# Pacing of the indirect row gathers on the Pool queue in the attention stream (stream_pool)

A Trainium2 kernel in raw Bass, reviewed for correctness before it was run.

## The reference

~~~python
import numpy as np
import jax
import jax.numpy as jnp
def _softmax(x, axis=-1):
    return jax.nn.softmax(x, axis=axis)
def _gelu(x):
    return jax.nn.gelu(x, approximate=True)
def _silu(x):
    return jax.nn.silu(x)
def _sigmoid(x):
    return jax.nn.sigmoid(x)
def _layernorm(x, axis=-1, eps=1e-05):
    m = jnp.mean(x, axis=axis, keepdims=True)
    v = jnp.var(x, axis=axis, keepdims=True)
    return (x - m) / jnp.sqrt(v + eps)
def _scatter_add(tgt, idx, src, axis=0):
    return tgt.at[idx].add(src)
def _segment_sum(src, seg, n):
    return jax.ops.segment_sum(src, seg, n)
kernel_name = 'mk_gnn_preln_d4_gnn_r32_31e075'
def setup_inputs(seed: int=0):
    np.random.seed(seed)
    _w = jnp.asarray
    def _rec_inputs():
        import jax
        import jax.numpy as jnp
        _gk = jax.random.key(seed)
        x = -0.0003713 + 1 * jax.random.normal(jax.random.fold_in(_gk, 1), (3125, 128), jnp.float32)
        src = jax.random.randint(jax.random.fold_in(_gk, 2), (50000,), 0, 3125, jnp.int32)
        dst = jax.random.randint(jax.random.fold_in(_gk, 3), (50000,), 0, 3125, jnp.int32)
        _o = jnp.argsort(dst, stable=True)
        src = src[_o]
        dst = dst[_o]
        return (x, src, dst)
    x, src, dst = _rec_inputs()
    def _L0_gnn_setup():
        import jax, jax.numpy as jnp
        import numpy as np
        NUM_NODES = 3125
        NUM_EDGES = 50000
        D = 128
        key = jax.random.key(seed)
        k1, k2, k3, k4 = jax.random.split(key, 4)
        x = jax.random.normal(k1, (NUM_NODES, D), dtype=jnp.float32)
        W_lin = jax.random.normal(k2, (D, D), dtype=jnp.float32) * (1.0 / np.sqrt(D))
        W_agg = jax.random.normal(k3, (D, D), dtype=jnp.float32) * (1.0 / np.sqrt(D))
        edge_index = jax.random.randint(k4, (2, NUM_EDGES), 0, NUM_NODES, dtype=jnp.int64)
        return {'x': x, 'W_lin': W_lin, 'W_agg': W_agg, 'edge_index': edge_index}
    _L0_gnn_all = _L0_gnn_setup()
    _L0_gnn_in = {k: v for k, v in _L0_gnn_all.items() if k in ('W_lin', 'W_agg')}
    del _L0_gnn_all
    def _L1_gnn_setup():
        import jax, jax.numpy as jnp
        import numpy as np
        N, E = (50000, 18750)
        IN, H, M, OUT = (128, 256, 256, 128)
        def _sage(x, src, dst, W_l, b_l, W_r, n):
            agg = jax.ops.segment_sum(x[src], dst, num_segments=n)
            deg = jax.ops.segment_sum(jnp.ones((src.shape[0],), x.dtype), dst, num_segments=n)
            agg = agg / jnp.maximum(deg, 1.0)[:, None]
            return agg @ W_l.T + b_l + x @ W_r.T
        key = jax.random.key(seed)
        ks = jax.random.split(key, 20)
        def lin(k, o, i):
            s = 1.0 / np.sqrt(i)
            return jax.random.normal(k, (o, i), jnp.float32) * s
        inp = {'x': jax.random.normal(ks[0], (N, IN), jnp.float32), 'edge_index': jax.random.randint(ks[1], (2, E), 0, N, jnp.int64), 'W_l1': lin(ks[2], H, IN), 'b_l1': jnp.zeros((H,), jnp.float32), 'W_r1': lin(ks[3], H, IN), 'W_l2': lin(ks[4], H, H), 'b_l2': jnp.zeros((H,), jnp.float32), 'W_r2': lin(ks[5], H, H), 'res1_W': lin(ks[6], H, IN), 'res1_b': jnp.zeros((H,), jnp.float32), 'res2_W': lin(ks[7], H, IN), 'res2_b': jnp.zeros((H,), jnp.float32), 'fc1_W': lin(ks[8], M, H), 'fc1_b': jnp.zeros((M,), jnp.float32), 'fc2_W': lin(ks[9], M, M), 'fc2_b': jnp.zeros((M,), jnp.float32), 'fc3_W': lin(ks[10], OUT, M), 'fc3_b': jnp.zeros((OUT,), jnp.float32)}
        return inp
    _L1_gnn_all = _L1_gnn_setup()
    _L1_gnn_in = {k: v for k, v in _L1_gnn_all.items() if k in ('W_l1', 'b_l1', 'W_r1', 'W_l2', 'b_l2', 'W_r2', 'res1_W', 'res1_b', 'res2_W', 'res2_b', 'fc1_W', 'fc1_b', 'fc2_W', 'fc2_b', 'fc3_W', 'fc3_b')}
    del _L1_gnn_all
    def _L2_gnn_setup():
        import jax, jax.numpy as jnp
        import numpy as np
        N = 10000
        E = 20000
        D_IN = 128
        D_OUT = 128
        key = jax.random.key(seed)
        k1, k2, k3, k4, k5, k6, k7 = jax.random.split(key, 7)
        x = jax.random.normal(k1, (N, D_IN), dtype=jnp.float32)
        edge_index = jax.random.randint(k2, (2, E), 0, N, dtype=jnp.int64)
        s = 1.0 / np.sqrt(D_IN)
        W_self = jax.random.uniform(k3, (D_OUT, D_IN), minval=-s, maxval=s, dtype=jnp.float32)
        b_self = jax.random.uniform(k4, (D_OUT,), minval=-s, maxval=s, dtype=jnp.float32)
        W_nei = jax.random.uniform(k5, (D_OUT, D_IN), minval=-s, maxval=s, dtype=jnp.float32)
        b_nei = jax.random.uniform(k6, (D_OUT,), minval=-s, maxval=s, dtype=jnp.float32)
        return {'x': x, 'edge_index': edge_index, 'W_self': W_self, 'b_self': b_self, 'W_nei': W_nei, 'b_nei': b_nei}
    _L2_gnn_all = _L2_gnn_setup()
    _L2_gnn_in = {k: v for k, v in _L2_gnn_all.items() if k in ('W_self', 'b_self', 'W_nei', 'b_nei')}
    del _L2_gnn_all
    def _L3_gnn_setup():
        import jax, jax.numpy as jnp
        import numpy as np
        N = 3125
        E = 50000
        IN_DIM = 128
        OUT_DIM = 128
        H = 4
        HD = OUT_DIM // H
        NEG_SLOPE = 0.2
        EPS_SOFTMAX = 1e-08
        EPS_LN = 1e-05
        def _attention_aggregate(h_proj, sender, receiver, attn_vec, num_nodes):
            h_sender = h_proj[sender]
            h_receiver = h_proj[receiver]
            e = jnp.einsum('ehd,hd->eh', h_sender, attn_vec[:, :HD]) + jnp.einsum('ehd,hd->eh', h_receiver, attn_vec[:, HD:])
            e = jax.nn.leaky_relu(e, NEG_SLOPE)
            e_max = jax.ops.segment_max(e, receiver, num_segments=num_nodes)
            alpha = jnp.exp(e - e_max[receiver])
            alpha_sum = jax.ops.segment_sum(alpha, receiver, num_segments=num_nodes)
            alpha = alpha / (alpha_sum[receiver] + EPS_SOFTMAX)
            msg = h_sender * alpha[..., None]
            return jax.ops.segment_sum(msg, receiver, num_segments=num_nodes)
        key = jax.random.key(seed)
        ks = jax.random.split(key, 6)
        h = jax.random.normal(ks[0], (N, IN_DIM), dtype=jnp.float32)
        edge_index = jax.random.randint(ks[1], (2, E), 0, N, dtype=jnp.int32)
        W = jax.random.normal(ks[2], (IN_DIM, OUT_DIM), dtype=jnp.float32) / np.sqrt(IN_DIM)
        W_self = jax.random.normal(ks[3], (IN_DIM, OUT_DIM), dtype=jnp.float32) / np.sqrt(IN_DIM)
        a_in = jax.random.normal(ks[4], (H, 2 * HD), dtype=jnp.float32) * 0.01
        a_out = jax.random.normal(ks[5], (H, 2 * HD), dtype=jnp.float32) * 0.01
        bias = jnp.zeros((OUT_DIM,), dtype=jnp.float32)
        ln_gamma = jnp.ones((OUT_DIM,), dtype=jnp.float32)
        ln_beta = jnp.zeros((OUT_DIM,), dtype=jnp.float32)
        return {'h': h, 'edge_index': edge_index, 'W': W, 'W_self': W_self, 'a_in': a_in, 'a_out': a_out, 'bias': bias, 'ln_gamma': ln_gamma, 'ln_beta': ln_beta}
    _L3_gnn_all = _L3_gnn_setup()
    _L3_gnn_in = {k: v for k, v in _L3_gnn_all.items() if k in ('W', 'W_self', 'a_in', 'a_out', 'bias', 'ln_gamma', 'ln_beta')}
    del _L3_gnn_all
    return {'x': x, 'src': src, 'dst': dst, 'L0_gnn_W_lin': _L0_gnn_in['W_lin'], 'L0_gnn_W_agg': _L0_gnn_in['W_agg'], 'L1_gnn_W_l1': _L1_gnn_in['W_l1'], 'L1_gnn_b_l1': _L1_gnn_in['b_l1'], 'L1_gnn_W_r1': _L1_gnn_in['W_r1'], 'L1_gnn_W_l2': _L1_gnn_in['W_l2'], 'L1_gnn_b_l2': _L1_gnn_in['b_l2'], 'L1_gnn_W_r2': _L1_gnn_in['W_r2'], 'L1_gnn_res1_W': _L1_gnn_in['res1_W'], 'L1_gnn_res1_b': _L1_gnn_in['res1_b'], 'L1_gnn_res2_W': _L1_gnn_in['res2_W'], 'L1_gnn_res2_b': _L1_gnn_in['res2_b'], 'L1_gnn_fc1_W': _L1_gnn_in['fc1_W'], 'L1_gnn_fc1_b': _L1_gnn_in['fc1_b'], 'L1_gnn_fc2_W': _L1_gnn_in['fc2_W'], 'L1_gnn_fc2_b': _L1_gnn_in['fc2_b'], 'L1_gnn_fc3_W': _L1_gnn_in['fc3_W'], 'L1_gnn_fc3_b': _L1_gnn_in['fc3_b'], 'L2_gnn_W_self': _L2_gnn_in['W_self'], 'L2_gnn_b_self': _L2_gnn_in['b_self'], 'L2_gnn_W_nei': _L2_gnn_in['W_nei'], 'L2_gnn_b_nei': _L2_gnn_in['b_nei'], 'L3_gnn_W': _L3_gnn_in['W'], 'L3_gnn_W_self': _L3_gnn_in['W_self'], 'L3_gnn_a_in': _L3_gnn_in['a_in'], 'L3_gnn_a_out': _L3_gnn_in['a_out'], 'L3_gnn_bias': _L3_gnn_in['bias'], 'L3_gnn_ln_gamma': _L3_gnn_in['ln_gamma'], 'L3_gnn_ln_beta': _L3_gnn_in['ln_beta']}
def reference(x, src, dst, L0_gnn_W_lin, L0_gnn_W_agg, L1_gnn_W_l1, L1_gnn_b_l1, L1_gnn_W_r1, L1_gnn_W_l2, L1_gnn_b_l2, L1_gnn_W_r2, L1_gnn_res1_W, L1_gnn_res1_b, L1_gnn_res2_W, L1_gnn_res2_b, L1_gnn_fc1_W, L1_gnn_fc1_b, L1_gnn_fc2_W, L1_gnn_fc2_b, L1_gnn_fc3_W, L1_gnn_fc3_b, L2_gnn_W_self, L2_gnn_b_self, L2_gnn_W_nei, L2_gnn_b_nei, L3_gnn_W, L3_gnn_W_self, L3_gnn_a_in, L3_gnn_a_out, L3_gnn_bias, L3_gnn_ln_gamma, L3_gnn_ln_beta):
    import jax
    import jax.numpy as jnp
    def _L0_gnn_ref(x, W_lin, W_agg, edge_index):
        import jax, jax.numpy as jnp
        import numpy as np
        NUM_NODES = 3125
        NUM_EDGES = 50000
        D = 128
        row, col = (edge_index[0], edge_index[1])
        num_nodes = x.shape[0]
        msgs = x[row]
        summed = jax.ops.segment_sum(msgs, col, num_segments=num_nodes)
        count = jax.ops.segment_sum(jnp.ones((row.shape[0],), x.dtype), col, num_segments=num_nodes)[:, None]
        agg = summed / jnp.maximum(count, 1.0)
        out = agg @ W_agg.T + x @ W_lin.T
        norm = jnp.linalg.norm(out, axis=-1, keepdims=True)
        return out / jnp.maximum(norm, 1e-12)
    def _L1_gnn_ref(x, edge_index, W_l1, b_l1, W_r1, W_l2, b_l2, W_r2, res1_W, res1_b, res2_W, res2_b, fc1_W, fc1_b, fc2_W, fc2_b, fc3_W, fc3_b):
        import jax, jax.numpy as jnp
        import numpy as np
        N, E = (50000, 18750)
        IN, H, M, OUT = (128, 256, 256, 128)
        def _sage(x, src, dst, W_l, b_l, W_r, n):
            agg = jax.ops.segment_sum(x[src], dst, num_segments=n)
            deg = jax.ops.segment_sum(jnp.ones((src.shape[0],), x.dtype), dst, num_segments=n)
            agg = agg / jnp.maximum(deg, 1.0)[:, None]
            return agg @ W_l.T + b_l + x @ W_r.T
        src, dst = (edge_index[0], edge_index[1])
        n = x.shape[0]
        res1 = x @ res1_W.T + res1_b
        res2 = x @ res2_W.T + res2_b
        h = jax.nn.elu(_sage(x, src, dst, W_l1, b_l1, W_r1, n))
        h = jax.nn.elu(_sage(h, src, dst, W_l2, b_l2, W_r2, n)) + res1
        h = jax.nn.elu(h @ fc1_W.T + fc1_b)
        h = jax.nn.elu(h @ fc2_W.T + fc2_b) + res2
        return jax.nn.softplus(h @ fc3_W.T + fc3_b)
    def _L2_gnn_ref(x, edge_index, W_self, b_self, W_nei, b_nei):
        import jax, jax.numpy as jnp
        import numpy as np
        N = 10000
        E = 20000
        D_IN = 128
        D_OUT = 128
        row, col = (edge_index[0], edge_index[1])
        n = x.shape[0]
        m = x[col]
        summed = jax.ops.segment_sum(m, row, num_segments=n)
        cnt = jax.ops.segment_sum(jnp.ones((m.shape[0],), m.dtype), row, num_segments=n)
        nei = summed / (cnt[:, None] + 1e-12)
        h = x @ W_self.T + b_self + nei @ W_nei.T + b_nei
        return jax.nn.relu(h)
    def _L3_gnn_ref(h, edge_index, W, W_self, a_in, a_out, bias, ln_gamma, ln_beta):
        import jax, jax.numpy as jnp
        import numpy as np
        N = 3125
        E = 50000
        IN_DIM = 128
        OUT_DIM = 128
        H = 4
        HD = OUT_DIM // H
        NEG_SLOPE = 0.2
        EPS_SOFTMAX = 1e-08
        EPS_LN = 1e-05
        def _attention_aggregate(h_proj, sender, receiver, attn_vec, num_nodes):
            h_sender = h_proj[sender]
            h_receiver = h_proj[receiver]
            e = jnp.einsum('ehd,hd->eh', h_sender, attn_vec[:, :HD]) + jnp.einsum('ehd,hd->eh', h_receiver, attn_vec[:, HD:])
            e = jax.nn.leaky_relu(e, NEG_SLOPE)
            e_max = jax.ops.segment_max(e, receiver, num_segments=num_nodes)
            alpha = jnp.exp(e - e_max[receiver])
            alpha_sum = jax.ops.segment_sum(alpha, receiver, num_segments=num_nodes)
            alpha = alpha / (alpha_sum[receiver] + EPS_SOFTMAX)
            msg = h_sender * alpha[..., None]
            return jax.ops.segment_sum(msg, receiver, num_segments=num_nodes)
        n = h.shape[0]
        h_proj = (h @ W).reshape(n, H, HD)
        h_self = h @ W_self
        src, dst = (edge_index[0], edge_index[1])
        h_in = _attention_aggregate(h_proj, src, dst, a_in, n)
        h_out = _attention_aggregate(h_proj, dst, src, a_out, n)
        combined = h_self + h_in.reshape(n, -1) + h_out.reshape(n, -1) + bias
        mean = combined.mean(axis=-1, keepdims=True)
        var = combined.var(axis=-1, keepdims=True)
        normed = (combined - mean) * jax.lax.rsqrt(var + EPS_LN)
        return normed * ln_gamma + ln_beta
    edge_index = jnp.stack([src, dst])
    h = jnp.maximum(_layernorm(x, axis=-1), 0.0)
    x = x + _L0_gnn_ref(h, L0_gnn_W_lin, L0_gnn_W_agg, edge_index)
    h = jnp.maximum(_layernorm(x, axis=-1), 0.0)
    x = x + _L1_gnn_ref(h, edge_index, L1_gnn_W_l1, L1_gnn_b_l1, L1_gnn_W_r1, L1_gnn_W_l2, L1_gnn_b_l2, L1_gnn_W_r2, L1_gnn_res1_W, L1_gnn_res1_b, L1_gnn_res2_W, L1_gnn_res2_b, L1_gnn_fc1_W, L1_gnn_fc1_b, L1_gnn_fc2_W, L1_gnn_fc2_b, L1_gnn_fc3_W, L1_gnn_fc3_b)
    h = jnp.maximum(_layernorm(x, axis=-1), 0.0)
    x = x + _L2_gnn_ref(h, edge_index, L2_gnn_W_self, L2_gnn_b_self, L2_gnn_W_nei, L2_gnn_b_nei)
    h = jnp.maximum(_layernorm(x, axis=-1), 0.0)
    x = x + _L3_gnn_ref(h, edge_index, L3_gnn_W, L3_gnn_W_self, L3_gnn_a_in, L3_gnn_a_out, L3_gnn_bias, L3_gnn_ln_gamma, L3_gnn_ln_beta)
    return x
_drawn_inputs = setup_inputs
def setup_inputs(seed=0):
    import zlib
    import numpy as np
    out = dict(_drawn_inputs(seed))
    spreads = {'L1_gnn_b_l1': (0.0, 0.272),
     'L1_gnn_b_l2': (0.0, 0.284),
     'L1_gnn_res1_b': (0.0, 0.1),
     'L1_gnn_res2_b': (0.0, 0.1),
     'L1_gnn_fc1_b': (0.0, 0.304),
     'L1_gnn_fc2_b': (0.0, 0.1),
     'L1_gnn_fc3_b': (0.0, 0.1),
     'L3_gnn_bias': (0.0, 0.1),
     'L3_gnn_ln_gamma': (1.0, 0.2),
     'L3_gnn_ln_beta': (0.0, 0.1)}
    factors = {'L3_gnn_a_in': 30.098, 'L3_gnn_a_out': 31.387}
    for name, (base, spread) in spreads.items():
        noise = np.random.default_rng([zlib.crc32(name.encode()), seed]).standard_normal(out[name].shape)
        drawn = base * np.exp(spread * noise) if base else spread * noise
        out[name] = jnp.asarray(drawn.astype(out[name].dtype))
    for name, factor in factors.items():
        out[name] = (out[name] * factor).astype(out[name].dtype)
    return out
~~~

## The kernel before

This version passed the check below.

Parts that the change does not touch are left out, as marked.

~~~python
from contextlib import ExitStack
import numpy as np
import concourse.bass as bass
from concourse import mybir
F32 = mybir.dt.float32
F16 = mybir.dt.float16
BF16 = mybir.dt.bfloat16
I32 = mybir.dt.int32
ALU = mybir.AluOpType
ACT = mybir.ActivationFunctionType
AX_X = mybir.AxisListType.X
P = 128
N_NODES, N_EDGES, D = 3125, 50000, 128
TILES = -(-N_NODES // P)
NP_ = TILES * P
TAIL = N_NODES - (TILES - 1) * P
EP = 125
EC = N_EDGES // EP
GROUP = 8
SLOTS = 2 * GROUP
LAP = 4
BANDS = 2
BW = NP_ // BANDS
BQ = 4
CELLS = TILES * BANDS
BUCKETS = (TILES, CELLS)
# ... lines 27 to 29 left out
CH = tuple(chunk_bound(b) for b in BUCKETS)
CHUNKS = max(CH)
ST = tuple(c // SLOTS for c in CH)
GR = tuple(c // GROUP for c in CH)
LP = tuple(c // (GROUP * LAP) for c in CH)
SB = (0, ST[0])
GB = (0, GR[0])
CB = (0, CH[0])
LB = (0, LP[0])
AHEAD_OH, AHEAD_T = 3, 2
RING = 3
HALVES = 2 * RING
BLK = 400
NBLK = NP_ // BLK
HEADS, HD = 4, 32
H1 = 256
SC = 4 * HEADS
SPLIT = 3
ROW_ATT = D + SPLIT * HEADS
RING1 = 3
NEG_BIG = -float(2.0 ** 100)
BANK = 512
DEG_COL = NP_
LAST = BUCKETS[0] - 1
C_ID, C_TRI, C_TRII, C_IOTA, C_ONE, C_PID = 0, 128, 256, 384, 384 + CHUNKS, 384 + CHUNKS + 128
C_PICK = C_PID + 1
C_ALL = C_PICK + HEADS * P
BASE = 8
SIGNS = SPLIT * HEADS + 2 * BASE + BASE // 2
_W = [("L0_lin", D), ("L0_agg", D), ("l1", H1), ("r1", H1), ("l2", 2 * H1), ("r2", 2 * H1), ("res1", H1),
      ("res2", H1), ("fc1", 2 * H1), ("fc2", 2 * H1), ("fc3", 2 * D), ("L2_self", D), ("L2_nei", D),
      ("L3_W", D), ("L3_self", D), ("L3_WT", D)]
W_AT = {}
# ... lines 63 to 66 left out
W_ALL = _at
BCOL = {"b_l1": 0, "b_l2": 2, "res1": 4, "res2": 6, "fc1": 8, "fc2": 10}
B_ALL = 12
ROW = {"fc3": 0, "L2_self": 1, "L2_nei": 2, "L3_bias": 3, "gamma": 4, "beta": 5}
ROWS = 6
# ... lines 72 to 78 left out
def gnn_kernel(nc, edges, x_in, consts, steps, weights, bias_cols, bias_rows, attn, out):
    with ExitStack() as ctx:
        def sb(name, shape, dt=F32):
            return ctx.enter_context(nc.sbuf_tensor(name, shape, dt))
        def sem(name):
            return ctx.enter_context(nc.semaphore(name))
        def dram(name, shape, dt=F32):
            return nc.dram_tensor(name, shape, dt, kind="Internal").ap()
        PS = ctx.enter_context(nc.psum_tensor("PS", [P, 8 * BANK], F32))
# ... lines 88 to 96 left out
        W = sb("W", [P, W_ALL])
# ... lines 98 to 123 left out
        ACT_COLS = 3
# ... lines 125 to 139 left out
        narrow = three(view(16000, SPLIT * NP_ // 2))
        wide = (three(view(19200, SPLIT * NP_ // 2)),
                [a.bitcast(BF16).rearrange("p (t f) -> p t f", t=TILES)
                 for a in (h_flat[:, 0:NP_ // 2], h_flat[:, NP_ // 2:NP_], view(16000, NP_ // 2))])
        rest2 = view(2 * NP_, 2 * NP_).rearrange("p (c n) -> p c n", c=2)
        strips = [view(24000 + s * NP_ // 2, NP_ // 2).bitcast(F16) for s in range(RING)]
        halves = [view(24000 + s * BW // 2, BW // 2).bitcast(F16) for s in range(HALVES)]
        place_at = ((0, 5000, 10000, 20800, 22000, 22200, 22648), (0, 10000, 20000, 21600, 22800, 24800, 25248))
        steps_h = view(26400, BW // 2).bitcast(F16)
        tabs = view(27200, CHUNKS + CELLS, 1).bitcast(I32)
        cell_turn, cell_end = tabs[:, 0:CHUNKS], tabs[:, CHUNKS:CHUNKS + CELLS]
        sort_v = view(23200, 4 * EC, EP).rearrange("p (a b) -> p a b", a=4)
        addr = view(28800, EC, EP).bitcast(I32)
        packed = view(28800 + EC, EC, EP).bitcast(I32)
        back_i = view(28512, CH[0]).bitcast(I32)
        A0 = [view(g * U0 * CHUNKS // 2, U0 * CHUNKS // 2, EP).bitcast(F16).rearrange("p (j c) -> p j c", j=U0)
              for g in range(4)]
        B0 = view(3584, 16 * P, EP).bitcast(F16).rearrange("p (g j k c) -> p g j k c", g=4, j=U0, k=2)
        eq0 = view(5632, 8 * P, EP).bitcast(F16).rearrange("p (g j c) -> p g j c", g=4, j=U0)
        dst_in = view(6656, CH[1])
        RING_D, RING_S, RING_A = 4, 2, 4
        oh_d = [view(7200 + s * BW // 2, BW // 2).bitcast(F16) for s in range(RING_D)]
        oh_s = [view(10400 + s * GROUP * P // 2, GROUP * P // 2).bitcast(F16).rearrange("p (c j) -> p c j", j=GROUP)
                for s in range(RING_S)]
        stage = [view(11424 + s * BW // 2, BW // 2).bitcast(F16) for s in range(RING_A)]
        iota_8 = view(14624, GROUP * P // 2).bitcast(F16).rearrange("p (c j) -> p c j", j=GROUP)
        key_h = view(14624 + GROUP * P // 2, CHUNKS // 2).bitcast(F16)
        blk = view(20800, 8 * BLK).rearrange("p (x o c n) -> p x o c n", x=2, o=2, c=2)
        EDGE = [HEADS * c for c in CH]
        RING2 = LAP
        big = view(0, 9 * EDGE[1])
        OH = view(21056, SLOTS * P).rearrange("p (s e) -> p s e", s=SLOTS)
        sT = view(23104, SLOTS * P // 2).bitcast(BF16).rearrange("p (s e) -> p s e", s=SLOTS)
        ring1 = view(24128, RING1 * GROUP * ROW_ATT).rearrange("p (b j f) -> p b j f", b=RING1, j=GROUP)
        rT = view(27488, 2 * HEADS * P, TILES).rearrange("p (d h e) -> p d h e", d=2, h=HEADS)
        score = view(28928, TILES * SC).rearrange("p (t c) -> p t c", t=TILES)
        ring2 = big[:, 0:RING2 * GROUP * ROW_ATT].rearrange("p (b j f) -> p b j f", b=RING2, j=GROUP)
        G_flat = view(18816, SLOTS * ROW_ATT)
        OH_flat = view(21056, SLOTS * P)
        def heads(at, d):
            return big[:, at * EDGE[d]:(at + 1) * EDGE[d]].rearrange("p (h k) -> p h k", h=HEADS)
        def pairs(at, d):
            return big[:, at * EDGE[d]:(at + 2) * EDGE[d]].rearrange("p (q k) -> p q k", q=2 * HEADS)
        mrb = [big[:, 0:3 * e].bitcast(BF16).rearrange("p (s q k) -> p s q k", s=SPLIT, q=2 * HEADS) for e in EDGE]
        cmax = [heads(3, d) for d in range(2)]
        mr = [pairs(4, d) for d in range(2)]
        ex_rest = [heads(4, d) for d in range(2)]
        er = [pairs(6, d) for d in range(2)]
        exb = [big[:, 6 * e:6 * e + SPLIT * e // 2].bitcast(BF16).rearrange("p (s h k) -> p s h k", s=SPLIT, h=HEADS)
               for e in EDGE]
        ex = [heads(8, d) for d in range(2)]
        sender = [view(16128, e).rearrange("p (h k) -> p h k", h=HEADS) for e in EDGE]
        reset = [view(16128 + e, e // 2).rearrange("p (a k) -> p a k", a=2) for e in EDGE]
        comb = rdeg[:, :].rearrange("p (t f) -> p t f", t=TILES)
        sE = [a[:, 0:SPLIT * e // 2].bitcast(BF16).rearrange("p (k c) -> p k c", c=SPLIT * HEADS)
              for a, e in ((h[:, :, :].rearrange("p t f -> p (t f)"), EDGE[0]), (W, EDGE[1]))]
        low = [W[:, at:at + c].bitcast(BF16).rearrange("p (k n) -> p k n", n=2) for at, c in ((2688, CH[0]), (3104, CH[1]))]
        high = [W[:, at:at + c // 2].bitcast(BF16) for at, c in ((3552, CH[0]), (3760, CH[1]))]
        digit_i = view(18816, 4 * CHUNKS).bitcast(I32).rearrange("p (n k) -> p n k", n=4)
        figures = W[:, 3984:3984 + BASE // 2].bitcast(BF16)
        eq = OH_flat.bitcast(BF16).rearrange("p (g j e) -> p g j e", g=LAP, j=GROUP)
        steps_at = PS[:, 7 * BANK:7 * BANK + P]
        ex_at = PS[:, 7 * BANK + P:7 * BANK + P + RING2 * GROUP * HEADS].rearrange("p (k h) -> p k h", h=HEADS)
        OHw = G_flat[:, 0:GROUP * P].bitcast(BF16).rearrange("p (g j e) -> p g j e", g=2, j=GROUP)
        ohT = G_flat[:, 0:LAP * GROUP * P // 2].bitcast(BF16).rearrange("p (g j e) -> p g j e", g=LAP, j=GROUP)
        A = dram("A", [NP_, NP_], F16)
        order0 = dram("order0", [P * CH[0], 1], I32)
        T_att = [dram(f"T_att{d}", [NP_, ROW_ATT]) for d in range(2)]
        spill = dram("spill", [P, sum(CH) * ROW_ATT])
        dve_step, act_step, pool_step = sem("dve_step"), sem("act_step"), sem("pool_step")
        loaded_edges, loaded_consts, loaded_x = sem("loaded_edges"), sem("loaded_consts"), sem("loaded_x")
        loaded_w, loaded_b, loaded_steps = sem("loaded_w"), sem("loaded_b"), sem("loaded_steps")
        edges_again = sem("edges_again")
        zeros_ready, x_cleared = sem("zeros_ready"), sem("x_cleared")
        counts_ready, counts_summed = sem("counts_ready"), sem("counts_summed")
        chunks_ready, chunks_summed = sem("chunks_ready"), sem("chunks_summed")
        bounds_ready, tiles_summed = sem("bounds_ready"), sem("tiles_summed")
        prod_ready, prod_used = sem("prod_ready"), sem("prod_used")
        placed, addr_ready = sem("placed"), sem("addr_ready")
        eq_ready, payload_ready, perm0_used = sem("eq_ready"), sem("payload_ready"), sem("perm0_used")
        sorted_ready = sem("sorted_ready")
        pads_written, scattered, order0_here = sem("pads_written"), sem("scattered"), sem("order0_here")
        order0_ready = sem("order0_ready")
        apart_ready, apart_seen = sem("apart_ready"), sem("apart_seen")
        src_ready, dst_ready, chunk_done = sem("src_ready"), sem("dst_ready"), sem("chunk_done")
        cell_out, slot_free = sem("cell_out"), sem("slot_free")
        cell_counted, dst_summed, dst_read = sem("cell_counted"), sem("dst_summed"), sem("dst_read")
        a_written = [sem(f"a_written{s}") for s in range(RING_A)]
        strip_here = [sem(f"strip_here{s}") for s in range(RING)]
        half_here = [sem(f"half_here{s}") for s in range(HALVES)]
        strip_used, half_used, strip_counted = sem("strip_used"), sem("half_used"), sem("strip_counted")
        hi_ready, mid_rest, mid_ready, lo_ready = sem("hi_ready"), sem("mid_rest"), sem("mid_ready"), sem("lo_ready")
        agg_ready = sem("agg_ready")
        src_spread, src_turned, src_read = sem("src_spread"), sem("src_turned"), sem("src_read")
        table = {n: sem(f"table_{n}") for n in ("att0", "att1")}
        digits_ready, paused = sem("digits_ready"), sem("paused")
        round_done = sem("round_done")
        scatters_begun = sem("scatters_begun")
        var_ready, std_ready, rstd_ready = sem("var_ready"), sem("std_ready"), sem("rstd_ready")
        h_ready, hT_summed, hT_ready = sem("h_ready"), sem("hT_summed"), sem("hT_ready")
        out0_summed, square_ready = sem("out0_summed"), sem("square_ready")
        sumsq_ready, len_ready = sem("sumsq_ready"), sem("len_ready")
        lin_ready, exp_ready, clipped = sem("lin_ready"), sem("exp_ready"), sem("clipped")
        elu_done, act_done = sem("elu_done"), sem("act_done")
        h1_turned = sem("h1_turned")
        fc3_summed, z_ready, log_ready = sem("fc3_summed"), sem("z_ready"), sem("log_ready")
        out2_summed = sem("out2_summed")
        wx_summed, wx_ready = sem("wx_summed"), sem("wx_ready")
        proj_summed, proj_ready = sem("proj_summed"), sem("proj_ready")
        score_summed, parts_ready = sem("score_summed"), sem("parts_ready")
        self_summed, self_ready = sem("self_summed"), sem("self_ready")
        rT_summed, rT_ready = sem("rT_summed"), sem("rT_ready")
        sT_summed, sT_ready = sem("sT_summed"), sem("sT_ready")
        masked_ready, reduced = sem("masked_ready"), sem("reduced")
        recv_summed, mr_ready, mrb_ready = sem("recv_summed"), sem("mr_ready"), sem("mrb_ready")
        scores_here, scores_brought = sem("scores_here"), sem("scores_brought")
        landed1 = [sem(f"landed1_{b}") for b in range(RING1)]
        spilled1 = [sem(f"spilled1_{b}") for b in range(RING1)]
        oh_again, turned, ohT_ready = sem("oh_again"), sem("turned"), sem("ohT_ready")
        er_summed, er_ready = sem("er_summed"), sem("er_ready")
        arg_ready, ex_ready, exb_ready = sem("arg_ready"), sem("ex_ready"), sem("exb_ready")
        ex_here = sem("ex_here")
        back = [sem(f"back{i}") for i in range(RING2)]
        oh_third, oh_cast, scaled_ready = sem("oh_third"), sem("oh_cast"), sem("scaled_ready")
        weighed, weighted_done, den_ready = sem("weighed"), sem("weighted_done"), sem("den_ready")
        x_final, stored = sem("x_final"), sem("stored")
        dve_link = linker(nc.vector, dve_step)
        pool_link = linker(nc.gpsimd, pool_step)
        act_link = linker(nc.scalar, act_step)
        block = ctx.enter_context(nc.Block())
        SORT = 7 * BANK
        COUNT, EARLIER, TOTAL, UPTO = SORT, SORT + CELLS, SORT + 2 * CELLS, SORT + 2 * CELLS + 1
        PROD = 4
        def place_views(d):
            m, s, pr, ev, cl, cm, ed = place_at[d]
            c = BUCKETS[d]
            return (view(m, c * EC // 2, EP).bitcast(F16), view(s, c * EC // 2, EP).bitcast(F16),
                    view(pr, PROD * EC, EP).rearrange("p (a b) -> p a b", a=PROD),
                    view(ev, 3 * EC, EP).bitcast(I32).rearrange("p (a b) -> p a b", a=3),
                    view(cl, EC // 2, EP).bitcast(F16), view(cm, CH[d], c),
                    view(ed, 2 * EC, EP).bitcast(I32).rearrange("p (a b) -> p a b", a=2))
        def place_dve(v, d):
            c = BUCKETS[d]
            masks, scan, prod, ev_i, cell_h, past, e_i = place_views(d)
            src_i, dst_i = e_i[:, 0, :], e_i[:, 1, :]
            m3 = masks.rearrange("p (t j) -> p t j", t=c)
            s3 = scan.rearrange("p (t j) -> p t j", t=c)
            if d == 0:
                dve_link(v.tensor_scalar(ev_i[:, 0, :], dst_i, 7, None, ALU.arith_shift_right))
                dve_link(v.tensor_copy(cell_h, ev_i[:, 0, :]))
            else:
                v.tensor_scalar(ev_i[:, 0, :], src_i, 7, None, ALU.arith_shift_right)
                dve_link(v.tensor_scalar(ev_i[:, 1, :], dst_i, float(BW), None, ALU.is_ge))
                dve_link(v.scalar_tensor_tensor(cell_h, ev_i[:, 0, :], float(BANDS), ev_i[:, 1, :], ALU.mult, ALU.add))
            for t in range(c):
                last = v.tensor_scalar(m3[:, t, :], cell_h, float(t), None, ALU.is_equal)
            dve_link(last)
            dve_link(v.tensor_tensor_scan(scan, masks, masks, 0.0, ALU.add, ALU.max))
            end, n, before, first, upto, chunks = (cnt[0:EP, i, 0:c] for i in range(6))
            dve_link(v.tensor_copy(end, s3[:, :, EC - 1]))
            v.tensor_copy(before[:, 1:c], end[:, 0:c - 1])
            dve_link(v.memset(before[:, 0:1], 0.0))
            v.tensor_tensor(n, end, before, ALU.subtract).then_inc(counts_ready, 1)
            v.wait_ge(counts_summed, d_turn(d))
            n_i, k_i = cnt_i[0:EP, 0, 0:c], cnt_i[0:EP, 1, 0:c]
            dve_link(v.tensor_scalar(n_i, PS[0:EP, COUNT:COUNT + c], float(P - 1), float(P), ALU.add, ALU.max))
            dve_link(v.tensor_scalar(k_i, n_i, 7, None, ALU.arith_shift_right))
            dve_link(v.tensor_copy(chunks, k_i))
            dve_link(v.tensor_tensor(before, PS[0:EP, EARLIER:EARLIER + c], before, ALU.subtract))
            dve_link(v.tensor_scalar(col_i[0:c, 0:1], PS[0:c, TOTAL:TOTAL + 1], float(P - 1), float(P), ALU.add, ALU.max))
            dve_link(v.tensor_scalar(col_i[0:c, 1:2], col_i[0:c, 0:1], 7, None, ALU.arith_shift_right))
            v.tensor_copy(col[0:c, 0:1], col_i[0:c, 1:2]).then_inc(chunks_ready, 1)
            v.wait_ge(chunks_summed, d_turn(d))
            dve_link(v.tensor_copy(col[0:c, 1:2], PS[0:c, UPTO:UPTO + 1]))
            v.tensor_scalar(past, iota[0:c, 0:CH[d]], col[0:c, 1:2], None, ALU.is_ge).then_inc(bounds_ready, 1)
            dve_link(v.tensor_tensor_scan(upto, chunks, chunks, 0.0, ALU.add, ALU.max))
            dve_link(v.tensor_tensor(first, upto, chunks, ALU.subtract))
            dve_link(v.tensor_scalar(first, first, float(P), -1.0, ALU.mult, ALU.add))
            dve_link(v.tensor_tensor(first, first, before, ALU.add))
            v.wait_ge(tiles_summed, d_turn(d))
            cell = PS[:, SORT:SORT + CH[d]]
            if d == 0:
                v.tensor_copy(tile_off[0:1, d, 0:CH[d]], cell[0:1, :])
                dve_link(v.tensor_copy(chunk_tile[:, d, 0:CH[d]], cell))
            else:
                cell_i = idx[:, 1, :]
                dve_link(v.tensor_copy(cell_i, cell))
                dve_link(v.tensor_scalar(cell_turn, cell_i[0:1, :], BANDS - 1, None, ALU.bitwise_and))
                dve_link(v.scalar_tensor_tensor(cell_turn, cell_turn, float(BQ * BANK), cell_i[0:1, :], ALU.mult, ALU.add))
                v.tensor_scalar(cell_turn, cell_turn, 1.0, None, ALU.add)
                v.tensor_copy(cell_end, upto[0:1, :])
# ... lines 331 to 506 left out
        HT_BLOCKS = -(-TILES // 4)
# ... lines 508 to 517 left out
        DEG_PIECES = HT_BLOCKS
# ... lines 519 to 576 left out
        HT_DONE = 3 * HT_BLOCKS
# ... lines 578 to 590 left out
        SPLITS = ((0, 8), (8, 16), (16, TILES))
        TURNS = 2 * HT_BLOCKS
        SPLIT_FROM = {1: 0, 2: len(SPLITS) + TURNS}
# ... lines 594 to 749 left out
        def first_norm(p):
# ... lines 751 to 764 left out
            pool_link(p.tensor_tensor(h[:, :, :], h[:, :, :], bc(st[:, 3, :], D), ALU.mult))
            p.nop().then_inc(h_ready, 1)
        def first_split(p):
            left = rdeg[:, :].rearrange("p (t f) -> p t f", t=TILES)
# ... lines 769 to 820 left out
        PAIRS = NBLK // 2
# ... lines 822 to 864 left out
        QUAD = 4
        UNITS = 2 * GROUP // QUAD
# ... lines 867 to 887 left out
        def top_pe(t, d):
            def turn(i, half):
                at = (4 + 2 * half) * BANK
                t.wait_ge(scores_brought, GB[d] + 2 * i + half + 1)
                t.wait_ge(digits_ready, 2 * (GB[d] + 2 * i + half) + 2)
                bank = PS[0:SIGNS, at:at + BANK].bitcast(BF16)
                for j in range(GROUP):
# ... lines 895 to 917 left out
        def top_dve(v, d):
            def digits(i, half):
                c = bass.ds(i * SLOTS + half * GROUP, GROUP)
                to = score_buf[:, half, :, SPLIT * HEADS:]
                v.tensor_tensor(to[:, :, 0:2 * BASE].rearrange("p j (n a) -> p j n a", n=2),
                                low[d][:, c, :].unsqueeze(3).to_broadcast([P, GROUP, 2, BASE]),
                                figures.unsqueeze(1).unsqueeze(1).to_broadcast([P, GROUP, 2, BASE]), ALU.is_equal) \
                    .then_inc(digits_ready, 1)
                v.tensor_tensor(to[:, :, 2 * BASE:], high[d][:, c].unsqueeze(2).to_broadcast([P, GROUP, BASE // 2]),
                                figures[:, 0:BASE // 2].unsqueeze(1).to_broadcast([P, GROUP, BASE // 2]), ALU.is_equal) \
                    .then_inc(digits_ready, 1)
            def reduce(i, half, units):
                for q in units:
# ... lines 931 to 945 left out
        def guard_dve(v, d):
# ... lines 947 to 956 left out
            dve_link(last)
            dve_link(v.tensor_tensor(cmax[d], mr[d][:, 0:HEADS, :], mr[d][:, HEADS:, :], ALU.max))
            v.wait_ge(recv_summed, d + 1)
            recv = PS[:, 0:4 * BANK].rearrange("p (h k) -> p h k", h=HEADS)[:, :, 0:CH[d]]
            v.tensor_copy(mr[d][:, HEADS:, :], recv)
            dve_link(v.tensor_tensor(mr[d][:, 0:HEADS, :], recv, cmax[d], ALU.add))
            v.scalar_tensor_tensor(mr[d][:, 0:HEADS, :], mr[d][:, 0:HEADS, :], 0.2, mr[d][:, 0:HEADS, :], ALU.mult, ALU.max) \
                .then_inc(mr_ready, 1)
            v.tensor_tensor(sender[d], sE[d][:, :, 0:HEADS].rearrange("p k h -> p h k"),
                            sE[d][:, :, HEADS:2 * HEADS].rearrange("p k h -> p h k"), ALU.add).then_inc(mr_ready, 1)
            v.wait_ge(mr_ready, 2 * d + 2)
            dve_link(v.tensor_tensor(sender[d], sender[d], sE[d][:, :, 2 * HEADS:].rearrange("p k h -> p h k"), ALU.add))
            for k in range(SPLIT):
                dve_link(v.tensor_copy(mrb[d][:, k, :, :], mr[d]))
                if k < SPLIT - 1:
                    dve_link(v.tensor_tensor(mr[d], mr[d], mrb[d][:, k, :, :], ALU.subtract))
            v.nop().then_inc(mrb_ready, 1)
            n0 = GB[d]
            def one_hot(i, b):
                n = n0 + LAP * i + b
                v.wait_ge(turned, n + 1)
                c = bass.ds((i * LAP + b) * GROUP, GROUP)
                v.tensor_tensor(eq[:, b % LAP, :, :], steps_at.unsqueeze(1).to_broadcast([P, GROUP, P]),
                                key[:, d, c].unsqueeze(2).to_broadcast([P, GROUP, P]), ALU.is_equal) \
                    .then_inc(oh_again, 1)
            def take(i, b):
                n = n0 + LAP * i + b
                v.wait_ge(er_summed, LAP + n + 1)
                c = bass.ds((i * LAP + b) * GROUP, GROUP)
                at = (4 + b % 2) * BANK
                v.tensor_reduce(er[d][:, :, c].rearrange("p q k -> p k q"),
                                PS[:, at:at + 24 * GROUP].rearrange("p (k s q) -> p k q s", s=SPLIT, q=8), AX_X,
                                ALU.add).then_inc(er_ready, 1)
            for b in range(AHEAD_OH):
                one_hot(0, b)
            with v.Fori(0, LP[d] - 1) as i:
                for b in range(LAP):
                    one_hot(i, b + AHEAD_OH)
                    take(i, b)
            for b in range(LAP):
                if b + AHEAD_OH < LAP:
                    one_hot(LP[d] - 1, b + AHEAD_OH)
                take(LP[d] - 1, b)
            v.wait_ge(er_ready, 2 + GB[d] + GR[d])
            dve_link(v.tensor_tensor(ex[d], sender[d], er[d][:, HEADS:, :], ALU.add))
            dve_link(v.scalar_tensor_tensor(ex[d], ex[d], 0.2, ex[d], ALU.mult, ALU.max))
            dve_link(v.tensor_tensor(ex[d], ex[d], er[d][:, 0:HEADS, :], ALU.subtract))
            v.tensor_scalar(ex[d], ex[d], 0.0, None, ALU.min).then_inc(arg_ready, 1)
        def guard_pe(t, d):
            t.wait_ge(reduced, 2 + UNITS * (GB[d] + GR[d]))
            for hd in range(HEADS):
                last = t.matmul(PS[:, hd * BANK:hd * BANK + CH[d]], rT[:, d, hd, :], tile_sel[:, d, 0:CH[d]],
                                start=True, stop=True)
            last.then_inc(recv_summed, 1)
            t.wait_ge(mrb_ready, d + 1)
            n0 = GB[d]
            def turn(i, b):
                n = n0 + LAP * i + b
                t.wait_ge(oh_again, n + 1)
                t.wait_ge(ohT_ready, n + 1)
                bank = PS[:, (b % LAP) * BANK:(b % LAP + 1) * BANK].bitcast(BF16)
                for j in range(GROUP):
                    last = t.transpose(bank[:, j * P:(j + 1) * P], eq[:, b % LAP, j, :], ident_b[:, :])
                last.then_inc(turned, 1)
            def take(i, b):
                n = n0 + LAP * i + b
                t.wait_ge(ohT_ready, LAP + n + 1)
                t.wait_ge(er_ready, n + 1)
                for j in range(GROUP):
                    at = (4 + b % 2) * BANK + 24 * j
                    k = bass.ds((i * LAP + b) * GROUP + j, 1)
                    last = t.matmul(PS[:, at:at + 24].rearrange("p (s q) -> p s q", s=SPLIT), ohT[:, b, j, :],
                                    mrb[d][:, :, :, k].rearrange("p s q k -> p s (q k)"), start=True, stop=True)
                last.then_inc(er_summed, 1)
            for b in range(AHEAD_T):
                turn(0, b)
            with t.Fori(0, LP[d] - 1) as i:
                for b in range(LAP):
                    turn(i, b + AHEAD_T)
                    take(i, b)
            for b in range(LAP):
                if b + AHEAD_T < LAP:
                    turn(LP[d] - 1, b + AHEAD_T)
                take(LP[d] - 1, b)
        def guard_act(a, d):
            with a.Fori(0, LP[d]) as i:
                for b in range(LAP):
                    n = GB[d] + LAP * i + b
                    a.wait_ge(turned, LAP + n + 1)
                    a.wait_ge(er_summed, n + 1)
                    bank = PS[:, b * BANK:(b + 1) * BANK].bitcast(BF16)
                    a.copy(ohT[:, b, :, :], bank.rearrange("p (j e) -> p j e", j=GROUP)).then_inc(ohT_ready, 1)
            a.wait_ge(arg_ready, d + 1)
            a.activation(ex[d], ex[d], ACT.Exp).then_inc(ex_ready, 1)
        ALL_GROUPS = sum(GR)
        def stream_pool(p):
            def gather(n):
                d, b = int(n >= GR[0]), n % RING1
                if n == 0:
                    p.wait_ge(order0_ready, 1)
                    for name in ("att0", "att1"):
                        p.wait_ge(table[name], 32)
                if n >= RING1:
                    p.wait_ge(spilled1[b], 16 * (n // RING1))
                    p.wait_ge(scores_here, n - RING1 + 1)
                for j in range(GROUP):
                    k = (n - GB[d]) * GROUP + j
                    p.indirect_dma_start(out=ring1[:, b, j, :], out_offset=None, in_=T_att[d][:, :],
                                         in_offset=bass.IndirectOffsetOnAxis(ap=idx[:, d, k:k + 1], axis=0)) \
                        .then_inc(landed1[b], 16)
                    p.nop().then_inc(paused, 1)
                    p.wait_ge(paused, n * GROUP + j + 1)
            def keep(n):
                d, b = int(n >= GR[0]), n % RING1
                g = (n - GB[d]) * GROUP
                p.wait_ge(landed1[b], 16 * GROUP * (n // RING1 + 1))
                p.tensor_copy(sE[d][:, g:g + GROUP, :], ring1[:, b, :, D:]).then_inc(scores_here, 1)
            for n in range(ALL_GROUPS):
                gather(n)
                if n:
                    keep(n - 1)
            keep(ALL_GROUPS - 1)
        def spill_sp(sp):
            with sp.Fori(0, ALL_GROUPS // RING1) as i:
                for b in range(RING1):
                    sp.wait_ge(landed1[b], 16 * GROUP * (i + 1))
                    c = bass.ds((i * RING1 + b) * (GROUP * ROW_ATT), GROUP * ROW_ATT)
                    sp.dma_start(spill[:, c], ring1[:, b, :, :].rearrange("p j f -> p (j f)")) \
                        .then_inc(spilled1[b], 16)
        def weighted_dve(v, d):
            v.wait_ge(ex_ready, d + 1)
            rest = ex[d]
            for k in range(SPLIT):
                dve_link(v.tensor_copy(exb[d][:, k, :, :], rest))
                if k < SPLIT - 1:
                    dve_link(v.tensor_tensor(ex_rest[d], rest, exb[d][:, k, :, :], ALU.subtract))
                    rest = ex_rest[d]
            v.nop().then_inc(exb_ready, 1)
            with v.Fori(0, LP[d]) as i:
                v.wait_ge(scaled_ready, GB[d] + RING2 * i + 1)
                k = bass.ds(i * (RING2 * GROUP), RING2 * GROUP)
                v.tensor_copy(ex_at, ex[d][:, :, k].rearrange("p h k -> p k h")).then_inc(ex_here, 1)
                v.wait_ge(ex_here, LB[d] + i + 1)
                for b in range(RING2):
                    half = b % 2
                    n = GB[d] + RING2 * i + b
                    v.wait_ge(weighed, n + RING2 - 1)
                    c = bass.ds((i * RING2 + b) * GROUP, GROUP)
                    v.tensor_tensor(OH[:, half * GROUP:(half + 1) * GROUP, :],
                                    steps_at.unsqueeze(1).to_broadcast([P, GROUP, P]),
                                    key[:, d, c].unsqueeze(2).to_broadcast([P, GROUP, P]), ALU.is_equal) \
                        .then_inc(oh_third, 1)
                    v.wait_ge(back[b], 16 * (LB[d] + i + 1))
                    g = ring2[:, b, :, 0:D].rearrange("p j (h f) -> p j h f", h=HEADS)
                    v.tensor_tensor(g, g, ex_at[:, b * GROUP:(b + 1) * GROUP, :].unsqueeze(3)
                                    .to_broadcast([P, GROUP, HEADS, HD]), ALU.mult).then_inc(scaled_ready, 1)
        def weighted_act(a, d):
            for b in range(RING1):
                a.wait_ge(spilled1[b], 16 * len(range(b, GB[d] + GR[d], RING1)))
            def bring(i, b):
                a.wait_ge(weighed, GB[d] + RING2 * i + b + 1)
                c = bass.ds((GB[d] + i * RING2 + b) * (GROUP * ROW_ATT), GROUP * ROW_ATT)
                a.dma_start(ring2[:, b, :, :].rearrange("p j f -> p (j f)"), spill[:, c]).then_inc(back[b], 16)
            def cast(i, b):
                a.wait_ge(oh_third, GB[d] + RING2 * i + b + 1)
                half = b % 2
                c = bass.ds((i * RING2 + b) * GROUP, GROUP)
                a.copy(exs[:, half, :, :].rearrange("p j (s h) -> p s h j", s=SPLIT), exb[d][:, :, :, c])
                a.copy(OHw[:, half, :, :], OH[:, half * GROUP:(half + 1) * GROUP, :]).then_inc(oh_cast, 1)
            for b in range(RING2 - 1):
                bring(0, b)
            with a.Fori(0, LP[d] - 1) as i:
                for b in range(RING2):
                    cast(i, b)
                    bring(i + 1 if b else i, (b - 1) % RING2)
            for b in range(RING2):
                cast(LP[d] - 1, b)
                if b == 0:
                    bring(LP[d] - 1, RING2 - 1)
        def weighted_pe(t, d):
            clear_psum(t)
            with t.Fori(0, LP[d]) as i:
                for b in range(RING2):
                    c = bass.ds((i * RING2 + b) * GROUP, GROUP)
                    tiles = load_tiles(t, d, c)
                    n = GB[d] + RING2 * i + b
                    t.wait_ge(scaled_ready, n + 2)
                    for j in range(GROUP):
                        s = (b % 2) * GROUP + j
                        add_to(t, PS[:, bass.ds(tiles[j] * P, P)], OH[:, s, :], ring2[:, b, j, 0:D])
                    t.wait_ge(oh_cast, n + 1)
                    for j in range(GROUP):
                        at = bass.ds(tiles[j] * (SPLIT * HEADS) + DEG_COL, SPLIT * HEADS)
                        last = add_to(t, PS[:, at], OHw[:, b % 2, j, :], exs[:, b % 2, j, :])
                    last.then_inc(weighed, 1)
            t.wait_ge(weighed, RING2 + GB[d] + GR[d])
            t.drain().then_inc(weighted_done, 1)
        def weighted_out_dve(v, d):
            v.wait_ge(weighted_done, d + 1)
            n = TILES * HEADS
            den = rden[:, 0, :]
            dve_link(v.tensor_reduce(den.rearrange("p (t h) -> p t h", h=HEADS), PS[:, DEG_COL:DEG_COL + SPLIT * n]
                                     .rearrange("p (t s h) -> p t h s", s=SPLIT, h=HEADS), AX_X, ALU.add))
            dve_link(v.tensor_scalar(den, den, 1e-8, None, ALU.add))
            dve_link(v.reciprocal(rden[:, 1, :], den))
            hv = h[:, :, :].rearrange("p t (h f) -> p (t h) f", h=HEADS)
            dve_link(v.tensor_tensor(hv, PS[:, 0:NP_].rearrange("p (n f) -> p n f", f=HD),
                                     rden[:, 1, :].unsqueeze(2).to_broadcast([P, n, HD]), ALU.mult))
            dve_link(v.tensor_tensor(comb, comb, h[:, :, :], ALU.add))
            v.nop().then_inc(den_ready, 1)
        @block.sync
        def _(sp):
# ... lines 1169 to 1226 left out
        def _(v):
# ... lines 1228 to 1233 left out
            v.wait_ge(loaded_steps, 16)
            v.nop().then_inc(placed, 1)
            permute_dve(v)
            build_dve(v)
# ... lines 1238 to 1256 left out
            dve_link(v.tensor_reduce(st[:, 6, :], h[:, :, :], AX_X, ALU.add))
            v.nop().then_inc(sumsq_ready, 1)
            v.wait_ge(len_ready, 1)
            dve_link(v.tensor_scalar(st[:, 7, :], st[:, 7, :], 1e-12, None, ALU.max))
# ... lines 1261 to 1290 left out
            for d in range(2):
# ... lines 1292 to 1294 left out
                for k in range(SPLIT):
# ... lines 1296 to 1298 left out
                    if k < SPLIT - 1:
                        dve_link(v.tensor_tensor(kept, left, part, ALU.subtract))
                        left = kept
            v.nop().then_inc(parts_ready, 1)
            v.wait_ge(proj_summed, 1)
            v.tensor_copy(h[:, :, :], ps3).then_inc(proj_ready, 1)
            v.wait_ge(self_summed, 1)
            dve_link(v.tensor_tensor(comb, ps3, row(brow[:, ROW["L3_bias"], :]), ALU.add))
            v.nop().then_inc(self_ready, 1)
            v.wait_ge(order0_here, 16)
            k0 = idx[:, 0, 0:CH[0]]
# ... lines 1310 to 1342 left out
        def _(t):
# ... lines 1344 to 1369 left out
            SUMS_A_STRIP = 4
            DEGREES_FROM = HT_BLOCKS + 3 + -(-TILES // SUMS_A_STRIP)
# ... lines 1372 to 1409 left out
            SPREAD_FROM = HT_BLOCKS + 4
# ... lines 1411 to 1481 left out
def pack_consts():
# ... lines 1483 to 1494 left out
    for digit, values in ((node % BASE, BASE), (node // BASE % BASE, BASE), (node // BASE ** 2, BASE // 2)):
        other = np.where(digit[None, :] != np.arange(values)[:, None], NEG_BIG, 0.0)
        c[at:at + values, C_PICK:C_ALL] = np.tile(other, (1, HEADS))
# ... lines 1498 to 1523 left out
def kernel(**inp):
# ... lines 1525 to 1530 left out
    arrays = {"edges": np.stack([g("src"), g("dst")]), "x_in": g("x"), "consts": pack_consts(),
              "steps": np.tile(np.arange(BW, dtype=np.float16), (P, 1)),
              "weights": pack_weights(g), "bias_cols": pack_bias_cols(g), "bias_rows": np.stack([g(n) for n in rows]),
              "attn": pack_attn(g)}
    ap = {n: nc.dram_tensor(n, a.shape, mybir.dt.from_np(a.dtype), kind="ExternalInput").ap()
          for n, a in arrays.items()}
    out = nc.dram_tensor("out", [N_NODES, D], F32, kind="ExternalOutput").ap()
# ... lines 1538 to 1541 left out
~~~

## The change

The gather stream fetches the attention table rows of every chunk with one indirect DMA per chunk, eight to a group, into a ring of three group buffers. The change drops the `nop` and its `paused` semaphore, which made Pool stop after every issue. It bounds the transfers in flight by real completions instead: before issuing a gather, Pool waits until the one `FLYING = 2` places earlier has landed. The `landed1` semaphores already count those landings, so no new semaphore is needed.

~~~diff
--- before.py
+++ after.py
@@ -231,9 +231,9 @@
         hi_ready, mid_rest, mid_ready, lo_ready = sem("hi_ready"), sem("mid_rest"), sem("mid_ready"), sem("lo_ready")
         agg_ready = sem("agg_ready")
         src_spread, src_turned, src_read = sem("src_spread"), sem("src_turned"), sem("src_read")
         table = {n: sem(f"table_{n}") for n in ("att0", "att1")}
-        digits_ready, paused = sem("digits_ready"), sem("paused")
+        digits_ready = sem("digits_ready")
         round_done = sem("round_done")
         scatters_begun = sem("scatters_begun")
         var_ready, std_ready, rstd_ready = sem("var_ready"), sem("std_ready"), sem("rstd_ready")
         h_ready, hT_summed, hT_ready = sem("h_ready"), sem("hT_summed"), sem("hT_ready")
@@ -1048,8 +1048,9 @@
                     a.copy(ohT[:, b, :, :], bank.rearrange("p (j e) -> p j e", j=GROUP)).then_inc(ohT_ready, 1)
             a.wait_ge(arg_ready, d + 1)
             a.activation(ex[d], ex[d], ACT.Exp).then_inc(ex_ready, 1)
         ALL_GROUPS = sum(GR)
+        FLYING = 2
         def stream_pool(p):
             def gather(n):
                 d, b = int(n >= GR[0]), n % RING1
                 if n == 0:
@@ -1060,13 +1061,14 @@
                     p.wait_ge(spilled1[b], 16 * (n // RING1))
                     p.wait_ge(scores_here, n - RING1 + 1)
                 for j in range(GROUP):
                     k = (n - GB[d]) * GROUP + j
+                    if n or j >= FLYING:
+                        m, q = divmod(n * GROUP + j - FLYING, GROUP)
+                        p.wait_ge(landed1[m % RING1], 16 * (GROUP * (m // RING1) + q + 1))
                     p.indirect_dma_start(out=ring1[:, b, j, :], out_offset=None, in_=T_att[d][:, :],
                                          in_offset=bass.IndirectOffsetOnAxis(ap=idx[:, d, k:k + 1], axis=0)) \
                         .then_inc(landed1[b], 16)
-                    p.nop().then_inc(paused, 1)
-                    p.wait_ge(paused, n * GROUP + j + 1)
             def keep(n):
                 d, b = int(n >= GR[0]), n % RING1
                 g = (n - GB[d]) * GROUP
                 p.wait_ge(landed1[b], 16 * GROUP * (n // RING1 + 1))
~~~

## The check

The check is the build for the chip, then a run in the instruction-level simulator with its race detector on. The run must end, and the outputs must be finite and agree with the reference within bounds. The ways it can end:

A. it passes
B. a data race: two accesses to the same memory (SBUF, PSUM or DRAM) that nothing orders, a PSUM bank conflict among them
C. a semaphore race: a wait that different increments can meet, or an increment or clear that is not ordered with a wait and can change what the wait sees
D. deadlock or hang: instructions wait on each other for ever, whether the build finds the cycle, the simulator stops, or the run times out
E. NaN or inf turns up in an output or on the way
F. wrong values: finite, but they differ from the reference by more than the check allows
G. a read of memory that was never written or still holds another tile's data, or an access out of bounds
H. the build refuses the kernel: no space, an operand or instruction that the hardware rules do not allow, or a check of the builder such as low-precision accumulation
I. the chip stops the program with an error

## The review, before the run

Sizes first. The `low` and `high` offsets give CH = (416, 448), so GR = (52, 56) and `ALL_GROUPS` = 108. That makes 864 gathers, and 36 groups for each of the three `landed1` semaphores. The loop in `spill_sp` has 108 / 3 = 36 trips, which matches.

**Ring buffers.** Pool's DMAs write `ring1[:, b]`. SP's spill and Pool's `keep` read it.
- Reuse is held by `p.wait_ge(spilled1[b], 16 * (n // RING1))` and `p.wait_ge(scores_here, n - RING1 + 1)`. Both lines are unchanged.
- When `gather(n)` starts, `keep` has run through n-2, so `scores_here` can reach n-1 and the wait for n-2 is met.
- Both readers wait for `16 * GROUP * (round + 1)`, the full total of everything issued so far on that semaphore. The next round's increments come only after the spill, which follows SP's wait. These waits are sound.

**`paused`.** It ordered only Pool against its own `nop`; no visible data dependency used it. Its waits count from 1, so nothing earlier incremented it. The visible code has no other use.

**Deadlock.** Each new wait names a gather already issued two places earlier.
- For n = 1, j = 0, `divmod(6, 8)` gives m = 0, q = 6: wait for 16 * 7 = 112 on `landed1[0]`, when all eight gathers of group 0 have been issued.
- For n = 1, j = 1 the wait is for 128, also reachable.
- For n = 3, j = 2, m = 3 and q = 0: wait for 16 * 9 = 144 on `landed1[0]`. Gathers 0 and 1 of the second round have been issued, so it is reachable.
- SP's spill depends only on landings. No cycle appears.

**What each new wait proves.** This is the place that deserves the least trust: `p.wait_ge(landed1[m % RING1], 16 * (GROUP * (m // RING1) + q + 1))`.
- Take n = 0, j = 2. Gathers 0 and 1 are both issued, both carry `.then_inc(landed1[b], 16)` with b = 0, and neither has been waited for. The wait asks for 16 out of a possible 32.
- Gather 0 can supply those 16, or gather 1, or a mixture. The Trainium skill's "DMA: Bandwidth & Descriptors" page says each of up to 16 engines adds its own +1, that nothing orders completions across engines, and that two in-flight DMAs on one semaphore can satisfy an intermediate wait together. It advises one semaphore per in-flight slot.
- At j = 3 the wait asks for 32. Gathers 1 and 2 may both be outstanding, so the same doubt remains.
- Within a group's own count, the waits for q = 0..6 are all made with a later gather of that group outstanding on the same semaphore. Only q = 7, made at j = 1 of the next group, is a full total.
- Over the stream that is 107 * 7 + 6 = 755 ambiguous waits out of 862.

The old code never waited on a partial `landed1` count. `spilled1`, `back`, `strip_here`, `half_here` and `a_written` are split per slot, which is the separation this change loses inside a group.

**Effect on values.** The intermediate waits only pace issue, and the consumers use the full total, so the numbers should not change. The offence is against the semaphore discipline itself. A detector that asks which increments can meet a wait should report it early, at n = 0, j = 2. The change would survive if the detector treats DMAs on one Pool queue as completing in order.

**Shapes, indices, numerics.** The DMA operands, `idx[:, d, k:k + 1]`, the row width and the arithmetic are unchanged. `if n or j >= FLYING` avoids a negative index. `m % RING1` and `m // RING1` use the earlier gather's group, so group crossings are right. No new storage is allocated and one semaphore is freed.

Chances: A 15%, B 3%, C 76%, D 2%, E 0.5%, F 1%, G 0.5%, H 1.5%, I 0.5%.

Forecast: C

## The result

The version failed with a semaphore race.

~~~text
SemaphoreRace: Pool (I-1924) waits for semaphore $208 landed1_0 >= 16, which can be met by Pool (I-1918) (incremented it to 16) and also by Pool (I-1921) (incremented it to 32): on hardware the wait may pass after either.
~~~

## The repair

A later version passed the same check. Against the failing version:

~~~diff
--- before.py
+++ after.py
@@ -247,19 +247,19 @@
         wx_summed, wx_ready = sem("wx_summed"), sem("wx_ready")
         proj_summed, proj_ready = sem("proj_summed"), sem("proj_ready")
         score_summed, parts_ready = sem("score_summed"), sem("parts_ready")
         self_summed, self_ready = sem("self_summed"), sem("self_ready")
         rT_summed, rT_ready = sem("rT_summed"), sem("rT_ready")
         sT_summed, sT_ready = sem("sT_summed"), sem("sT_ready")
         masked_ready, reduced = sem("masked_ready"), sem("reduced")
         recv_summed, mr_ready, mrb_ready = sem("recv_summed"), sem("mr_ready"), sem("mrb_ready")
         scores_here, scores_brought = sem("scores_here"), sem("scores_brought")
-        landed1 = [sem(f"landed1_{b}") for b in range(RING1)]
+        landed1 = [[sem(f"landed1_{b}_{q}") for q in range(2)] for b in range(RING1)]
         spilled1 = [sem(f"spilled1_{b}") for b in range(RING1)]
         oh_again, turned, ohT_ready = sem("oh_again"), sem("turned"), sem("ohT_ready")
         er_summed, er_ready = sem("er_summed"), sem("er_ready")
         arg_ready, ex_ready, exb_ready = sem("arg_ready"), sem("ex_ready"), sem("exb_ready")
         ex_here = sem("ex_here")
         back = [sem(f"back{i}") for i in range(RING2)]
         oh_third, oh_cast, scaled_ready = sem("oh_third"), sem("oh_cast"), sem("scaled_ready")
         weighed, weighted_done, den_ready = sem("weighed"), sem("weighted_done"), sem("den_ready")
         x_final, stored = sem("x_final"), sem("stored")
@@ -1044,50 +1044,55 @@
                     n = GB[d] + LAP * i + b
                     a.wait_ge(turned, LAP + n + 1)
                     a.wait_ge(er_summed, n + 1)
                     bank = PS[:, b * BANK:(b + 1) * BANK].bitcast(BF16)
                     a.copy(ohT[:, b, :, :], bank.rearrange("p (j e) -> p j e", j=GROUP)).then_inc(ohT_ready, 1)
             a.wait_ge(arg_ready, d + 1)
             a.activation(ex[d], ex[d], ACT.Exp).then_inc(ex_ready, 1)
         ALL_GROUPS = sum(GR)
         FLYING = 2
+        PER = GROUP // FLYING
         def stream_pool(p):
             def gather(n):
                 d, b = int(n >= GR[0]), n % RING1
                 if n == 0:
                     p.wait_ge(order0_ready, 1)
                     for name in ("att0", "att1"):
                         p.wait_ge(table[name], 32)
                 if n >= RING1:
                     p.wait_ge(spilled1[b], 16 * (n // RING1))
                     p.wait_ge(scores_here, n - RING1 + 1)
                 for j in range(GROUP):
                     k = (n - GB[d]) * GROUP + j
-                    if n or j >= FLYING:
-                        m, q = divmod(n * GROUP + j - FLYING, GROUP)
-                        p.wait_ge(landed1[m % RING1], 16 * (GROUP * (m // RING1) + q + 1))
+                    if n:
+                        p.wait_ge(landed1[(n - (j < FLYING)) % RING1][j % FLYING],
+                                  16 * (PER * ((n - (j < FLYING)) // RING1) + (j - FLYING) % GROUP // FLYING + 1))
+                    elif j >= FLYING:
+                        p.wait_ge(landed1[0][j % FLYING], 16 * (j // FLYING))
                     p.indirect_dma_start(out=ring1[:, b, j, :], out_offset=None, in_=T_att[d][:, :],
                                          in_offset=bass.IndirectOffsetOnAxis(ap=idx[:, d, k:k + 1], axis=0)) \
-                        .then_inc(landed1[b], 16)
+                        .then_inc(landed1[b][j % FLYING], 16)
             def keep(n):
                 d, b = int(n >= GR[0]), n % RING1
                 g = (n - GB[d]) * GROUP
-                p.wait_ge(landed1[b], 16 * GROUP * (n // RING1 + 1))
+                for q in range(FLYING):
+                    p.wait_ge(landed1[b][q], 16 * PER * (n // RING1 + 1))
                 p.tensor_copy(sE[d][:, g:g + GROUP, :], ring1[:, b, :, D:]).then_inc(scores_here, 1)
             for n in range(ALL_GROUPS):
                 gather(n)
                 if n:
                     keep(n - 1)
             keep(ALL_GROUPS - 1)
         def spill_sp(sp):
             with sp.Fori(0, ALL_GROUPS // RING1) as i:
                 for b in range(RING1):
-                    sp.wait_ge(landed1[b], 16 * GROUP * (i + 1))
+                    for q in range(FLYING):
+                        sp.wait_ge(landed1[b][q], 16 * PER * (i + 1))
                     c = bass.ds((i * RING1 + b) * (GROUP * ROW_ATT), GROUP * ROW_ATT)
                     sp.dma_start(spill[:, c], ring1[:, b, :, :].rearrange("p j f -> p (j f)")) \
                         .then_inc(spilled1[b], 16)
         def weighted_dve(v, d):
             v.wait_ge(ex_ready, d + 1)
             rest = ex[d]
             for k in range(SPLIT):
                 dve_link(v.tensor_copy(exb[d][:, k, :, :], rest))
                 if k < SPLIT - 1:
~~~

## Which parts matter

Each of these was run through the same check:

- only the part of the repair at lines 1053 to 1053 (from `def stream_pool(p):`) of the failing version: failed with a semaphore race, as before

## Why

The fault is the new wait inside `gather`:

`p.wait_ge(landed1[m % RING1], 16 * (GROUP * (m // RING1) + q + 1))`

together with the increment after it, `.then_inc(landed1[b], 16)`. All eight gathers of a group count on one semaphore, and the wait is written as if that count rose in issue order.

In group 0, gathers 0 and 1 are issued with no wait on `landed1`, since `if n or j >= FLYING` is false for both. Each adds 16 to `landed1[0]`. Before gather 2, `divmod(0, 8)` gives m = 0 and q = 0, so Pool waits for 16. Up to 32 can come from the two gathers in flight.

The message says this with the same numbers: `landed1_0 >= 16` can be met by I-1918 (to 16) and by I-1921 (to 32). No other wait on `landed1[0]` asks for 16; `keep` and `spill_sp` ask for 128 in the first round. So I-1924 is the wait at n = 0, j = 2, and the two increments are those of gathers 0 and 1.

The pattern repeats. At any j from 2 to 7 the wait asks for one DMA's worth less than has been issued on that semaphore, and so does the wait at j = 0 of the next group (112 of 128 in the first round). Only the one at j = 1 asks for the whole total. The tool printed the first case; whether it would report each later one is not shown.

The repair makes `landed1` two semaphores per ring buffer, indexed by `j % FLYING`. Within a group, a gather and the one two places earlier share a semaphore, and its neighbour uses the other.
- For j >= 2 the wait is for 16 * (4 * round + (j - 2) // 2 + 1). That is everything issued so far on that semaphore.
- For j < 2, `(j - FLYING) % GROUP // FLYING + 1` is 4, the full count of the previous group's half.

No second gather on a semaphore is issued before the first is waited for. Each wait can therefore be met only by the increment it means. This is a cure: the wait now proves that one particular DMA has landed.

The declaration, the increment's index and the two waits in `gather` carry the cure. The loops over `q` in `keep` and `spill_sp` are needed to follow the split: each half counts 4 gathers a group, hence `16 * PER`. The waits they replace already asked for full totals and were not the fault.

`PER = GROUP // FLYING` is only a constant. The run with the part at line 1053 alone, which inserts that line, failed as before. No other part was run alone, and the rest is interdependent.

What the old `paused` stop protected, if anything, is not shown. Neither is any gain in time from the two gathers in flight.

## On a chip

The ambiguity is real on a chip: the Trainium skill's "DMA: Bandwidth & Descriptors" page says that each engine posts its own +1 and that two DMAs in flight on one semaphore can together meet a wait meant for the first. By the code shown, the early waits only pace the issue, while `keep` and `spill_sp` wait for full totals, so the likely harm is more than two gathers unfinished at once rather than wrong data. Whether that excess would hurt is not shown and not run.

## The review in hindsight

The review was right, and its first suspect was the wait that the tool reported. The deciding step was to set the wait's value against what was in flight: "The wait asks for 16 out of a possible 32", at n = 0, j = 2. It also separated these partial waits from those of `keep` and `spill_sp`, which ask for the full total, and so arrived at C rather than B or F.

It left one escape open: "The change would survive if the detector treats DMAs on one Pool queue as completing in order." The skill page it had just cited denies that order on the hardware, and the message shows that the checker does not assume it here. No flaw changed the forecast.

## What to carry to other kernels

When a serial stop after each DMA is replaced by a window of several in flight, compare each wait's value with the total issued so far on that semaphore. If the wait asks for less than that total, check whether more than one increment can meet it, as here, where two gathers could be in flight on it. Give each slot of the window its own semaphore, as the repair does and as the Trainium skill's "DMA: Bandwidth & Descriptors" page advises, and adjust every consumer's count to the split.
